# A change to a kernel

A Trainium2 kernel in raw Bass. Each change is traced through the code before it is run; then its result is given, and at the end why.

## The inputs

The reference program's inputs, by name, type and shape:

~~~text
L0_attn_x: float32 [2, 2048, 256]
L0_attn_rms_w: float32 [256]
L0_attn_Wf_w: float32 [256, 256]
L0_attn_Wf_b: float32 [256]
L0_attn_Wzg_w: float32 [256, 256]
L0_attn_Wz_w: float32 [256, 256]
L0_attn_Wga_w: float32 [256, 256]
L0_attn_Wgb_w: float32 [256, 256]
L0_attn_Wout_w: float32 [256, 256]
L0_attn_Wout_b: float32 [256]
L0_ffn_Wr: float32 [256, 4]
L0_ffn_br: float32 [4]
L0_ffn_Wg: float32 [4, 256, 1024]
L0_ffn_Wu: float32 [4, 256, 1024]
L0_ffn_Wd: float32 [4, 1024, 256]
L1_attn_W_in: float32 [1024, 256]
L1_attn_conv_w: float32 [512, 4]
L1_attn_conv_b: float32 [512]
L1_attn_W_x: float32 [160, 512]
L1_attn_W_dt: float32 [512, 128]
L1_attn_b_dt: float32 [512]
L1_attn_A_log: float32 [512, 16]
L1_attn_D: float32 [512]
L1_attn_W_out: float32 [256, 512]
L1_attn_b_out: float32 [256]
L1_ffn_weight: float32 [256, 256]
L1_ffn_bias: float32 [256]
~~~

## The kernel

This version passes the check below. Parts that the changes do not touch are left out, as marked.

~~~python
from contextlib import ExitStack
import concourse.bass as bass
from concourse import mybir
P = 128
B, T, D = 2, 2048, 256
KB = D // P
TILES = B * T // P
TPC = 4
CH = TPC * P
CPB = T // CH
CHUNKS = B * CPB
TPB = T // P
S0 = 256
SB = S0 // P
# ... lines 15 to 17 left out
SLOTS = TILES + NE - 1
ROWS = SLOTS + 1
FILL = 3
# ... lines 21 to 26 stand in the diff
XR = DR + 2 * DS
EPS = 1e-5
PARTS = 3
B_MIX, B_GATE, B_OUT = range(3)
F32 = mybir.dt.float32
# ... lines 32 to 37 left out
AX_X = mybir.AxisListType.X
PROJ_F, PROJ_ZG, PROJ_Z, PROJ_GA, PROJ_GB = range(5)
# ... lines 40 to 44 left out
SOFT_STEPS = 2 * DB
# ... lines 46 to 112 left out
def build(nc, a, out):
    with ExitStack() as ctx:
        def sem(name):
            return ctx.enter_context(nc.semaphore(name))
        def sb(stack, name, shape, dt=F32):
            return stack.enter_context(nc.sbuf_tensor(name, shape, dt))
        sorted_x = nc.dram_tensor("sorted_x", (ROWS * P, WIDE), F32).ap()
# ... lines 120 to 124 left out
        ident = sb(ctx, "ident", [P, P])
        one = sb(ctx, "one", [P, 1])
        w_in = sb(ctx, "w_in", [P, KB, 2 * DI])
        w_x = sb(ctx, "w_x", [P, DB, XR])
# ... lines 129 to 135 stand in the diff
        dest_u = sb(ctx, "dest_u", [P, TILES], U32)
        top_w = sb(ctx, "top_w", [P, TILES])
        idx4 = sb(ctx, "idx4", [P, TPC], U32)
        neg_half = sb(ctx, "neg_half", [P, TILES])
        l0 = ExitStack()
        x_sb = sb(l0, "x_sb", [P, TILES, D])
        w_g = sb(l0, "w_g", [P, NE * KB * FF])
        w_u = sb(l0, "w_u", [P, NE * KB * FF])
        w_d = sb(l0, "w_d", [P, NE * FB * D])
        w0 = sb(l0, "w0", [P, 5, KB, S0])
        wo_f = sb(l0, "wo_f", [P, SB, D])
        wo_b = sb(l0, "wo_b", [P, 3, SB, D], BF16)
# ... lines 148 to 155 stand in the diff
        var0 = sb(l0, "var0", [P, TILES])
        tmp0 = sb(l0, "tmp0", [P, 4, TILES])
        rstd0 = sb(l0, "rstd0", [P, TILES])
        rr0 = sb(l0, "rr0", [P, TILES])
        rt = sb(l0, "rt", [P, 8, TILES, NE])
        rs = sb(l0, "rs", [P, 8, TILES])
# ... lines 162 to 168 left out
        z_sb = sb(l0, "z_sb", [P, SB, CH], BF16)
        og_sb = sb(l0, "og_sb", [P, SB, CH], BF16)
        h_sb = sb(l0, "h_sb", [P, SB, CH], BF16)
        gated = sb(l0, "gated", [P, SB, CH], BF16)
        carry0 = sb(l0, "carry0", [P, SB], BF16)
# ... lines 174 to 179 stand in the diff
        wo_r = f_sb[:].bitcast(F32).rearrange("p s c -> p (s c)").rearrange("p (s d) -> p s d", s=SB)
        xgT = f_sb[:].bitcast(F32).rearrange("p s c -> p (s c)")[:, 0:KB * P].rearrange("p (k t) -> p k t", k=KB)
        silu_g, hid = sg_z, sg_a
        free0 = x_sb[:].rearrange("p t d -> p (t d)")
        xg = free0[:, 0:XG_BUFS * WIDE].rearrange("p (u d) -> p u d", d=WIDE)
# ... lines 185 to 195 left out
        bw_w, bw_t = gated[:].bitcast(F32), wo_f
        bw_a = sb(l0, "bw_a", [P, KB])
# ... lines 198 to 209 left out
        xn2T = [sb(l1, f"xn2T{b}", [P, KB, CH]) for b in range(B)]
# ... lines 211 to 219 left out
        soft = du = xpad[:, :, KC - 1:]
        tap = y_fin = conv_y
# ... lines 222 to 227 stand in the diff
        ld_w1 = sem("ld_w1")
        ld_bw = sem("ld_bw")
# ... lines 230 to 236 left out
        rstd_ready = sem("rstd_ready")
        tile_stats = sem("tile_stats")
# ... lines 239 to 243 left out
        logits_ready = sem("logits_ready")
        shifted = sem("shifted")
# ... lines 246 to 251 stand in the diff
        xr_turned = sem("xr_turned")
        xrT_ready = sem("xrT_ready")
# ... lines 254 to 257 left out
        gated_ready = sem("gated_ready")
        mix_ready = sem("mix_ready")
        mix_added = sem("mix_added")
        mix_stored = sem("mix_stored")
        scattered = sem("scattered")
        eid_ready = sem("eid_ready")
        xg_loaded = [sem(f"xg_loaded{i}") for i in range(XG_BUFS)]
        xm_fetched = [sem(f"xm_fetched{i}") for i in range(POST_BUFS)]
        row_scattered = [sem(f"row_scattered{i}") for i in range(POST_BUFS)]
        x_copied = sem("x_copied")
# ... lines 268 to 271 left out
        xg_turned = sem("xg_turned")
# ... lines 273 to 279 left out
        ye_ready = sem("ye_ready")
        bw_ready = sem("bw_ready")
        bw_turned = sem("bw_turned")
        bwT_ready = sem("bwT_ready")
# ... lines 284 to 336 left out
        def wait_past(eng, semaphore, value):
            if not isinstance(value, int) or value > 0:
                eng.wait_ge(semaphore, value)
        @block.sync
        def _(sp):
# ... lines 342 to 349 stand in the diff
            sp.wait_ge(zero_set, 2)
            for s in range(0, ROWS, FILL):
                sp.dma_start(sorted_x[s * P:(s + FILL) * P, :].rearrange("(n p) d -> p n d", p=P),
                             empty).then_inc(zero_filled, 16)
            for t, name in ((w_g, "w_g"), (w_u, "w_u"), (w_d, "w_d")):
                sp.dma_start(t[:], a[name]).then_inc(ld_moe, 16)
            for t, name in ((w_in, "w_in"), (w_x, "w_x"), (w_dt, "w_dt"), (w_out, "w_out"),
                            (cols1, "cols1"), (negA, "a_log")):
                sp.dma_start(t[:], a[name]).then_inc(ld_w1, 16)
# ... lines 359 to 375 stand in the diff
                load(j)
            for j in range(SLOTS - POST_BUFS, SLOTS):
                sp.wait_ge(row_scattered[j % POST_BUFS], 16 * (j // POST_BUFS + 1))
            sp.sem_inc(layer0_done, 1)
            sp.wait_ge(layer0_done, 5)
            def tiles_of(c):
                lo = c % B * TPB + c // B * TPC
                return slice(lo, lo + TPC)
            def load_xn(c):
                if c > 0:
                    wait_full(sp, c - 3, "XN1")
                sp.dma_start(x_ld[:], x1_xn_t[:, tiles_of(c), D:2 * D]).then_inc(xn2_in, 16)
            def load_x1(c):
                wait_past(sp, out_ready, 2 * c)
                sp.dma_start(x1[:], x1_xn_t[:, tiles_of(c), 0:D]).then_inc(x1_in, 16)
            def store_chunk(c):
                sp.wait_ge(out_ready, 2 * c + 2)
                sp.dma_start(out[:, tiles_of(c), :], g_out[c % B][:]).then_inc(stored, 16)
            def store_c(c):
                wait_freed(sp, c - 1, "BC")
                sp.dma_start(c_rows[c:c + 1, :, :], bc_rows[DS:2 * DS, :]).then_inc(c_stored, 16)
            def load_c(q, m):
                sp.wait_ge(c_stored, 16 * q + 16)
                wait_past(sp, hc_ready, DS * q + 2 * m - 2)
                slot = 2 * m % STATE_BUFS
                src = c_rows[q:q + 1, 2 * m:2 * m + 2, :].broadcast_to([P, 2, CH])
                sp.dma_start(c_bc[:, slot:slot + 2, :], src).then_inc(c_loaded[m % 2], 16)
# ... lines 403 to 418 left out
            for i in range(TPC):
                at = tiles_of(CHUNKS - 1).start + i
                sp.wait_ge(tile_done, i + 1)
                sp.dma_start(out[:, at:at + 1, :], g_out[(CHUNKS - 1) % B][:, i:i + 1, :]).then_inc(stored, 16)
            sp.wait_ge(stored, 16 * (CHUNKS - 1 + TPC))
        @block.gpsimd
        def _(pool):
# ... lines 426 to 428 left out
            pool.memset(ones[:], 1.0).then_inc(set_done, 1)
# ... lines 430 to 442 stand in the diff
                pool.sem_inc(pool_passed, 1)
                for i in range(TPC):
                    pool.indirect_dma_start(
                        sorted_x[:], bass.IndirectOffsetOnAxis(idx4[:, i:i + 1], 0), xn_st[:, i, :], None,
                    ).then_inc(scattered, 16)
            pool.wait_ge(scattered, 16 * TILES)
            def row_id(j):
                return bass.IndirectOffsetOnAxis(xg[:, j % XG_BUFS, D + 1:D + 2].bitcast(U32), 0)
            def fetch(j):
                pool.wait_ge(xg_loaded[j % XG_BUFS], 16 * (j // XG_BUFS + 1))
# ... lines 453 to 465 left out
            pool.wait_ge(x_copied, 16)
# ... lines 467 to 479 left out
            def residual(q, h):
# ... lines 481 to 483 left out
                pool.tensor_tensor(o_st, o_st, x1[:, 2 * h:2 * h + 2, :], ALU.add).then_inc(out_ready, 1)
            def spread_du(q, n):
# ... lines 486 to 488 left out
                pool.tensor_tensor(dbuT[at % DBU_BUFS][:], duT[q % B][:],
                                   bT[q % B][:, :, n:n + 1].broadcast_to([P, TPC, DI]), ALU.mult).then_inc(dbuT_pool, 1)
# ... lines 491 to 519 left out
            for i in range(TPC):
                o_st = g_out[(CHUNKS - 1) % B][:, i, :]
                pool.wait_ge(tile_gated, i + 1)
                pool.wait_ge(x1_in, 16 * CHUNKS)
# ... lines 524 to 530 stand in the diff
                    act.wait_ge(xn_turned, KB * c + k + 1)
                    act.copy(normedT[u][:, k, :], bank[2 * u + k][:]).then_inc(xnT_ready, 1)
            def copy_logits(c, u):
                act.wait_ge(logits_made, c + 1)
                wait_past(act, logits_ready, c - 1)
                act.copy(logitsT[:, u, :], bank[4 + u][0:NE, :]).then_inc(logits_copied, 1)
# ... lines 537 to 541 left out
            def turn_inputs(c):
                for k in range(KB):
                    act.wait_ge(xr_turned, KB * c + k + 1)
                    wait_past(act, proj_ready, 10 * c)
                    act.activation(xT[:, k, :], bank[k][:], ACT.Copy, scale=cols0[:, k, 0:1]).then_inc(xrT_ready, 1)
            def mixer(c, ahead):
                for s in range(SB):
                    r = 10 * c + 5 * s
                    act.wait_ge(proj_ready, r + PROJ_F + 1)
                    wait_past(act, gated_ready, SB * c)
                    act.activation(f_sb[:, s, :], bank[2 + PROJ_F][:], ACT.Sigmoid,
                                   bias=cols0[:, s, 1:2]).then_inc(sig_ready, 1)
# ... lines 554 to 556 left out
                    act.activation(sg_a[:, s, :], bank[2 + PROJ_GA][:], ACT.Sigmoid).then_inc(sig_ready, 1)
# ... lines 558 to 564 stand in the diff
            with act.Fori(1, CHUNKS - 1) as c:
# ... lines 566 to 571 stand in the diff
                act.wait_ge(up_ready, 2 * j + half + 1)
                act.activation(silu_g[:, half, :], bank[1 + 2 * half][:], ACT.Silu).then_inc(silu_ready, 1)
            def turn_hidden(j, half):
                act.wait_ge(hid_turned, 2 * j + half + 1)
                act.copy(hidT[:, half * FB // 2:(half + 1) * FB // 2, :], bank[5 + half][:]).then_inc(hidT_ready, 1)
# ... lines 577 to 580 left out
            def silu_out(j):
# ... lines 582 to 584 left out
                act.activation(ye[:, j % 2, :], bank[7][:, 0:D], ACT.Silu,
                               scale=xg[:, j % XG_BUFS, D:D + 1]).then_inc(ye_ready, 1)
# ... lines 587 to 599 stand in the diff
                turn_hidden(j, 0)
# ... lines 601 to 604 left out
            act.wait_ge(bwT_ready, 1)
            act.sem_inc(layer0_done, 1)
            act.wait_ge(layer0_done, 5)
            def x_half(t, d):
# ... lines 609 to 611 left out
                if d == 0:
                    act.copy(xpad[:, :, 0:KC - 1], halo[b][:]).then_inc(x_padded, 1)
                act.copy(xpad[:, d, KC - 1:], place(t, f"X{d}")[:]).then_inc(x_padded, 1)
                act.wait_ge(x_padded, step + 2)
                act.activation(tap[:, d, :], xpad[:, d, 0:CH], ACT.Copy, scale=cols1[:, d, 0:1]).then_inc(tap_ready, 1)
                if d == DB - 1:
                    act.copy(halo[b][:], xpad[:, :, CH:CH + KC - 1]).then_inc(x_padded, 1)
# ... lines 619 to 634 left out
            def softplus(t, d):
                M, step = place(t, f"DL{d}"), SOFT_STEPS * (t + 1) + 2 * d
                wait_full(act, t, f"DL{d}")
                act.activation(soft[:, d, :], M[:], ACT.Abs, bias=cols1[:, d, KC + 1:KC + 2]).then_inc(soft_step, 1)
# ... lines 639 to 708 left out
        def _(v):
            steps = [0]
            def then(ins):
# ... lines 712 to 724 stand in the diff
                diff, sq = tmp0[:, 2, part], tmp0[:, 3, part]
                then(v.tensor_tensor(mean, me, mo, ALU.add))
                then(v.tensor_scalar(mean, mean, 0.5, None, ALU.mult))
                then(v.tensor_tensor(diff, me, mo, ALU.subtract))
                then(v.scalar_tensor_tensor(diff, diff, 0.25, diff, ALU.mult, ALU.mult))
                then(v.tensor_tensor(sq, qe, qo, ALU.add))
                then(v.scalar_tensor_tensor(var, sq, 1.0 / D, diff, ALU.mult, ALU.add))
                v.tensor_scalar(tmp0[:, 0, part], var, EPS, None, ALU.add).then_inc(stats_ready, 1)
            def normed_tiles(c, u):
                wait_past(v, xn_turned, KB * (c - 1))
                for i in range(TPC):
# ... lines 736 to 757 stand in the diff
                if isinstance(c, int) and c == 0:
                    v.wait_ge(xn_turned, KB * CHUNKS)
                wait_past(v, xr_turned, KB * c)
                for i in range(TPC):
                    t = c * TPC + i
                    ins = v.tensor_scalar(xr_st[:, i, :], x_sb[:, bass.ds(t, 1), :], mean0[:, bass.ds(t, 1)],
# ... lines 764 to 786 stand in the diff
                return x.unsqueeze(1).broadcast_to([P, TILES, NE])
            br, prio = small[:, 0:NE], small[:, NE:2 * NE]
            steps128 = small[:, 2 * NE:2 * NE + TILES]
# ... lines 790 to 795 stand in the diff
            then(v.tensor_reduce(rs[:, 0, :], logits, AX_X, ALU.max))
            v.tensor_tensor(shift, logits, per_tile(rs[:, 0, :]), ALU.subtract).then_inc(shifted, 1)
            then(v.tensor_tensor(eq, logits, per_tile(rs[:, 0, :]), ALU.is_equal))
            then(v.tensor_tensor(eq, eq, per_expert(prio), ALU.mult))
            then(v.tensor_reduce(rs[:, 1, :], eq, AX_X, ALU.max))
# ... lines 801 to 831 left out
            def mixer(c, b, ahead):
# ... lines 833 to 837 left out
                wait_past(v, scattered, 64 * c)
                wait_past(v, mix_added, 2 * c)
# ... lines 840 to 846 left out
                for s in range(SB):
                    r = 10 * c + 5 * s
                    v.wait_ge(proj_ready, r + PROJ_Z + 1)
# ... lines 850 to 863 left out
                    v.tensor_tensor(gated[:, s, :], og_sb[:, s, :], h_sb[:, s, :],
                                    ALU.mult).then_inc(gated_ready, 1)
# ... lines 866 to 868 left out
                for h in range(2):
# ... lines 870 to 872 left out
                    v.tensor_tensor(mix_st[:, 2 * h:2 * h + 2, :],
                                    bank[7 - h][:].rearrange("p (t d) -> p t d", d=D),
                                    xn_st[:, 2 * h:2 * h + 2, 0:D], ALU.add).then_inc(mix_added, 1)
            for b in range(B):
                wait_past(v, gated_ready, SB * CPB * b)
# ... lines 878 to 880 left out
                with v.Fori(CPB * b + 1, CPB * (b + 1) - last) as c:
# ... lines 882 to 896 stand in the diff
                v.tensor_tensor(hid[:, half, :], silu_g[:, half, :], bank[2 + 2 * half][:],
                                ALU.mult).then_inc(hid_ready, 1)
            def residual(j):
                u = j % POST_BUFS
                x1_e, made = row1[:, u, 0:D], 3 * j
                v.wait_ge(ye_ready, j + 1)
# ... lines 903 to 907 left out
                v.tensor_tensor(x1_e, x1_e, xm_in[:, u, 0:D], ALU.add).then_inc(x1_made, 1)
                v.wait_ge(x1_made, j + 1)
                v.bn_stats(st_e[:, u, :], x1_e).then_inc(v_post, 1)
# ... lines 911 to 913 left out
                v.tensor_scalar(mv_e[:, u, 2:3], mv_e[:, u, 1:2], EPS, None, ALU.add).then_inc(var_ready, 1)
            def normed_row(j):
                u = j % POST_BUFS
# ... lines 917 to 924 stand in the diff
                residual(j - 1)
# ... lines 926 to 930 left out
            v.wait_ge(bw_ready, 1)
# ... lines 932 to 941 left out
            def conv(t, d, part):
                M, step = place(t, f"X{d}"), 2 * DB * (t + 1) + 2 * d
                if part == 0:
                    v.wait_ge(tap_ready, DB * (t + 1) + d + 1)
                    v.scalar_tensor_tensor(M[:], M[:], cols1[:, d, KC - 1:KC], tap[:, d, :], ALU.mult,
                                           ALU.add).then_inc(conv_step, 1)
                if part == 1:
                    v.wait_ge(conv_step, step + 1)
                    v.scalar_tensor_tensor(M[:], xpad[:, d, 1:1 + CH], cols1[:, d, 1:2], M[:], ALU.mult,
                                           ALU.add).then_inc(conv_step, 1)
# ... lines 952 to 1024 left out
            for q in range(CHUNKS):
                if q > 1:
                    v.wait_ge(carry_done, DS * (q - 1))
                for u in range(UNITS):
# ... lines 1029 to 1033 left out
                    v.tensor_tensor_scan(h[:, d, :], dA[:, at % DA_BUFS, :], bank[4 + u % 2][:],
                                         carry1[q % B][:, n, d:d + 1], ALU.mult, ALU.add).then_inc(scan_done, 1)
# ... lines 1036 to 1052 left out
                    tile_result(i - 2)
            for i in range(2, TPC):
# ... lines 1055 to 1061 stand in the diff
                for k in range(KB):
                    for i in range(TPC):
                        ins = pe.transpose(bank[2 * u + k][:, i * P:(i + 1) * P],
                                           normed_st[u][:, i, k * P:(k + 1) * P], ident[:])
# ... lines 1066 to 1088 left out
            def ranks():
                pe.wait_ge(onehot_ready, 1)
                pe.wait_ge(set_done, 4)
                n = TILES * NE
                oh = rt[:, 4].rearrange("p t e -> p (t e)")
                pe.matmul(bank[7][:, n:2 * n], tri[:], oh, start=True, stop=True)
                pe.matmul(bank[7][:, 2 * n:3 * n], ones[:], oh, start=True, stop=True).then_inc(ranks_ready, 1)
            def turn_inputs(c):
                pe.wait_ge(xr_ready, c + 1)
                for k in range(KB):
# ... lines 1099 to 1112 stand in the diff
                            pe.wait_ge(sig_ready, 6 * c + 2)
                        if s > 0 and w == PROJ_Z:
                            pe.wait_ge(v_l0, L0_STEPS * c + 5)
                        if s == 0 and w == PROJ_GB:
                            wait_past(pe, mix_added, 2 * c)
                        for k in range(KB):
                            ins = pe.matmul(bank[2 + w][:], w0[:, w, k, s * P:(s + 1) * P], xT[:, k, :],
                                            start=(k == 0), stop=(k == KB - 1))
# ... lines 1121 to 1140 stand in the diff
            pe.wait_ge(ld_w0, 32)
            mixer(0, True)
            with pe.Fori(1, CHUNKS - 1) as c:
                mixer(c, True)
# ... lines 1145 to 1156 stand in the diff
                for n, w in enumerate((w_g, w_u)):
                    for k in range(KB):
                        ins = pe.matmul(bank[1 + 2 * half + n][:], xgT[:, k, :],
                                        w[:, bass.ds(e * (KB * FF) + (k * FF + half * HALF), HALF)],
                                        start=(k == 0), stop=(k == KB - 1))
# ... lines 1162 to 1174 stand in the diff
                    ins = pe.matmul(bank[7][:, 0:D], hidT[:, i, :], w_d[:, bass.ds(e * (FB * D) + i * D, D)],
                                    start=(i == 0), stop=(i == FB - 1))
# ... lines 1177 to 1198 stand in the diff
                down(j - 1, before)
                turn_hidden(j, 0)
# ... lines 1201 to 1208 left out
            def turn_xn2(t, k):
                pe.wait_ge(xn2_in, 16 * (t + 3))
                M = claim(t, f"XN{k}")
# ... lines 1212 to 1214 left out
            def x_half(t, d, k):
                if d == 0 and k == 0:
                    wait_freed(pe, t - 1, "XN1")
                M = claim(t, f"X{d}") if k == 0 else place(t, f"X{d}")
# ... lines 1219 to 1222 left out
            def z_part(t, i, k):
                M = claim(t, f"Z{i}") if k == 0 else place(t, f"Z{i}")
                ins = pe.matmul(M[:], xn2T[(t + 1) % B][:, k, i * P:(i + 1) * P], w_in[:, k, DI:2 * DI], start=(k == 0),
                                stop=(k == KB - 1))
                if k == KB - 1:
                    is_full(ins, t, f"Z{i}")
# ... lines 1229 to 1237 stand in the diff
                if d == 0:
                    pe.wait_ge(y_gated, TPC * t)
                M = claim(t, f"YF{d}")
                for i in range(TPC):
                    ins = pe.transpose(M[:, i * P:(i + 1) * P], zy[(t - 1) % B][:, i, d * P:(d + 1) * P], ident[:])
                is_full(ins, t, f"YF{d}")
            def low_rank(t, name, lo, n, d):
                if d == 0:
                    pe.wait_ge(xc_ready, DB * (t + 1) + DB)
                M = claim(t, name) if d == 0 else place(t, name)
# ... lines 1248 to 1250 left out
            def dt(t, d):
                if d == 0:
                    wait_freed(pe, t, "DT")
                M = claim(t, f"DL{d}")
                is_full(pe.matmul(M[:], w_dt[:, d * P:(d + 1) * P], dt_sb[:], start=True, stop=True), t, f"DL{d}")
            def turn_b(t):
                wait_freed(pe, t, "BC")
                M = claim(t, "BT")
# ... lines 1259 to 1262 left out
            def turn_du(t, d):
                pe.wait_ge(du_ready, DB * (t + 1) + d + 1)
                M = claim(t, f"DUT{d}")
                for i in range(TPC):
                    ins = pe.transpose(M[:, i * P:(i + 1) * P], du[:, d, i * P:(i + 1) * P], ident[:])
                is_full(ins, t, f"DUT{d}")
            def out_proj(t, h, part):
                i, half = divmod(part, 2)
                if h == 0 and part == 0:
# ... lines 1272 to 1281 stand in the diff
                if q + 1 < CHUNKS and u in PE_X:
                    x_half(q, *divmod(PE_X.index(u), KB))
# ... lines 1284 to 1381 left out
            def turn_tile(i):
                pe.wait_ge(y_gated, TPC * (CHUNKS - 1) + i + 1)
                for d in range(DB):
                    ins = pe.transpose(bank[i][:, d * P:(d + 1) * P], zy[(CHUNKS - 1) % B][:, i, d * P:(d + 1) * P],
                                       ident[:])
                ins.then_inc(tile_turned, 1)
            def out_tile(i):
                o, r = bank[TPC + i][:, 0:D], i * P
# ... lines 1390 to 1396 stand in the diff
            turn_tile(0)
# ... lines 1398 to 1403 left out
def kernel(L0_attn_x, L0_attn_rms_w, L0_attn_Wf_w, L0_attn_Wf_b, L0_attn_Wzg_w, L0_attn_Wz_w, L0_attn_Wga_w,
# ... lines 1405 to 1420 left out
    ids = (np.arange(P)[:, None] * TILES + np.arange(TILES)).astype(np.float32)
    arrays = {
        "x": rows(np.asarray(L0_attn_x).reshape(B * T, D)),
        "cols0": np.stack([rows(L0_attn_rms_w), rows(L0_attn_Wf_b)], 2),
        "w_r": rows(L0_ffn_Wr),
# ... lines 1426 to 1432 stand in the diff
        "w_g": experts[0], "w_u": experts[1], "w_d": experts[2],
        "w_in": rows(np.asarray(L1_attn_W_in).T),
        "w_x": rows(np.asarray(L1_attn_W_x).T),
        "w_dt": np.asarray(L1_attn_W_dt).T,
        "w_out": rows(np.asarray(L1_attn_W_out).T),
# ... lines 1438 to 1443 left out
    ins, aps = {}, {}
# ... lines 1445 to 1453 left out
~~~

## The check

Each version is built for the chip and then run in the instruction-level simulator with its race detector on. The run must end, and the outputs must be finite and agree with the reference within bounds. A version can fail by a data race, a semaphore race, a deadlock, NaN or inf, wrong values, a read of memory that it has not written, or a refusal by the build. The simulator fills memory that was never written with NaN and refuses most reads of bytes that still belong to an earlier tile.

## Change 1, to the kernel above

~~~diff
--- before.py
+++ after.py
@@ -21,6 +21,7 @@
 WIDE = D + 2
 TOKENS = B * T
 XG_BUFS = 8
+BW_TILE = 3
 POST_BUFS = 4
 DI, DS, DR, KC = 512, 16, 128, 4
 DB = DI // P
@@ -129,7 +130,7 @@
         w_dt = sb(ctx, "w_dt", [P, DI])
         w_out = sb(ctx, "w_out", [P, DB, D])
         bwT = sb(ctx, "bwT", [P, KB, D])
-        bias_b = sb(ctx, "bias_b", [PARTS, 3, D], BF16)
+        bias_b = sb(ctx, "bias_b", [PARTS, 3, 2, D], BF16)
         ones_b = sb(ctx, "ones_b", [PARTS, P], BF16)
         cols1 = sb(ctx, "cols1", [P, DB, KC + 3])
         negA = sb(ctx, "negA", [P, DB, DS])
@@ -148,8 +149,6 @@
         bias_f = sb(l0, "bias_f", [PARTS, 3 * D + PARTS])
         cols0 = sb(l0, "cols0", [P, 2, 2])
         w_r = sb(l0, "w_r", [P, KB, NE])
-        tri = sb(l0, "tri", [P, P])
-        ones = sb(l0, "ones", [P, P])
         small = sb(l0, "small", [P, 2 * NE + 2 * TILES + SLOTS + 1])
         st0 = sb(l0, "st0", [P, TILES, 6])
         mean0 = sb(l0, "mean0", [P, TILES])
@@ -174,6 +173,7 @@
         sg_z = sb(l0, "sg_z", [P, SB, CH])
         sg_a = sb(l0, "sg_a", [P, SB, CH])
         mix_st = rt[:].rearrange("p k t e -> p (k t e)").rearrange("p (t d) -> p t d", d=D)
+        tri, ones = (z_sb[:].bitcast(F32)[:, s, 0:P] for s in range(SB))
         empty = sg_a[:].rearrange("p s c -> p (s c)")[:, 0:FILL * WIDE].rearrange("p (t d) -> p t d", d=WIDE)
         normed_st, normedT = [xn_st, xr_st], [xT, sg_z]
         logitsT = rt[0:NE].rearrange("p k t e -> p (k t e)").rearrange("p (u t) -> p u t", t=CH)
@@ -222,6 +222,7 @@
         l1.close()
         bank = [ctx.enter_context(nc.psum_tensor(f"bank{i}", [P, 512], F32)) for i in range(8)]
         ld_x = [sem(f"ld_x{c}") for c in range(CHUNKS)]
+        ld_first = sem("ld_first")
         ld_small = sem("ld_small")
         ld_w0 = sem("ld_w0")
         ld_moe = sem("ld_moe")
@@ -246,6 +247,7 @@
         exp_ready = sem("exp_ready")
         onehot_ready = sem("onehot_ready")
         ranks_ready = sem("ranks_ready")
+        split_step = sem("split_step")
         split_ready = sem("split_ready")
         st_ready = sem("st_ready")
         xr_ready = sem("xr_ready")
@@ -342,8 +344,10 @@
             for c in range(CHUNKS):
                 sp.dma_start(x_sb[:, c * TPC:(c + 1) * TPC, :],
                              a["x"][:, c * TPC:(c + 1) * TPC, :]).then_inc(ld_x[c], 16)
-            for t, name in ((cols0, "cols0"), (w_r, "w_r"), (tri, "tri"), (small, "small"), (bias_f, "bias_f"),
-                            (ident, "ident")):
+                if c == 1:
+                    for t, name in ((ident, "ident"), (w_r, "w_r")):
+                        sp.dma_start(t[:], a[name]).then_inc(ld_first, 16)
+            for t, name in ((cols0, "cols0"), (tri, "tri"), (small, "small"), (bias_f, "bias_f")):
                 sp.dma_start(t[:], a[name]).then_inc(ld_small, 16)
             sp.dma_start(w0[:], a["w0"]).then_inc(ld_w0, 16)
             sp.dma_start(wo_f[:], a["wo"]).then_inc(ld_w0, 16)
@@ -359,17 +363,20 @@
             for c in range(CHUNKS):
                 sp.wait_ge(ld_x[c], 16)
             sp.dma_start(x_mix_t[:, :, 0:D], x_sb[:]).then_inc(x_copied, 16)
-            with sp.Fori(0, CHUNKS) as c:
+            def store_mixed(c):
                 sp.wait_ge(mix_added, 2 * c + 2)
                 sp.dma_start(x_mix_t[:, bass.ds(c * TPC, TPC), D:2 * D], mix_st).then_inc(mix_stored, 16)
+            with sp.Fori(0, CHUNKS - 1) as c:
+                store_mixed(c)
+            def load(j):
+                sp.dma_start(xg[:, j % XG_BUFS, :], sorted_x[j * P:(j + 1) * P, :]).then_inc(xg_loaded[j % XG_BUFS], 16)
+            sp.wait_ge(scattered, 16 * TILES)
+            sp.wait_ge(x_copied, 16)
+            for j in range(XG_BUFS):
+                load(j)
+            store_mixed(CHUNKS - 1)
             sp.wait_ge(mix_ready, 2 * CHUNKS)
             sp.dma_start(bw_w, a["bw_w"]).then_inc(ld_bw, 16)
-            sp.wait_ge(scattered, 16 * TILES)
-            sp.wait_ge(x_copied, 16)
-            def load(j):
-                sp.dma_start(xg[:, j % XG_BUFS, :], sorted_x[j * P:(j + 1) * P, :]).then_inc(xg_loaded[j % XG_BUFS], 16)
-            for j in range(XG_BUFS):
-                load(j)
             for j in range(XG_BUFS, SLOTS):
                 gone = j - XG_BUFS
                 sp.wait_ge(row_scattered[gone % POST_BUFS], 16 * (gone // POST_BUFS + 1))
@@ -430,13 +437,39 @@
             pool.memset(one[:], 1.0).then_inc(set_done, 1)
             pool.memset(ones_b[:], 1.0).then_inc(set_done, 1)
             pool.wait_ge(set_done, 4)
+            steps = [0]
+            def then(ins):
+                steps[0] += 1
+                ins.then_inc(split_step, 1)
+                pool.wait_ge(split_step, steps[0])
+            def split_output():
+                pool.wait_ge(ld_w0, 32)
+                then(pool.tensor_copy(wo_b[:, 0], wo_f[:]))
+                then(pool.tensor_tensor(wo_r, wo_f[:], wo_b[:, 0], ALU.subtract))
+                then(pool.tensor_copy(wo_b[:, 1], wo_r))
+                then(pool.tensor_tensor(wo_r, wo_r, wo_b[:, 1], ALU.subtract))
+                pool.tensor_copy(wo_b[:, 2], wo_r).then_inc(split_ready, 1)
+            def split_biases():
+                pool.wait_ge(ld_small, 16 * 4)
+                biases, taken = bias_f[:, 0:3 * D].rearrange("p (b d) -> p b d", d=D), bias_f[:, 3 * D:]
+                for k in range(PARTS - 1):
+                    part, less = (bias_b[:, :, half, :] for half in range(2))
+                    then(pool.tensor_copy(part, biases))
+                    then(pool.tensor_tensor(less, part, taken[:, k:k + 1].unsqueeze(2).broadcast_to([PARTS, PARTS, D]),
+                                            ALU.mult))
+                    then(pool.tensor_tensor(biases, biases, less, ALU.add))
+                for half in range(2):
+                    pool.tensor_copy(bias_b[:, :, half, :], biases).then_inc(split_ready, 1)
             quarter = TILES // 4
             for k in range(4):
                 part = slice(k * quarter, (k + 1) * quarter)
                 pool.wait_ge(stats_ready, k // 2 + 1)
                 pool.tensor_tensor(rstd0[:, part], tmp0[:, 0, part], neg_half[:, part], ALU.pow).then_inc(rstd_ready, 1)
+                if k == 1:
+                    split_output()
             pool.wait_ge(stats_ready, 3)
             pool.tensor_tensor(rr0[:], tmp0[:, 1, :], neg_half[:], ALU.pow).then_inc(rstd_ready, 1)
+            split_biases()
             pool.wait_ge(zero_filled, 16 * (ROWS // FILL))
             with pool.Fori(0, CHUNKS) as c:
                 pool.wait_ge(st_ready, c + 1)
@@ -524,7 +557,6 @@
                 pool.tensor_tensor(o_st, o_st, x1[:, i, :], ALU.add).then_inc(tile_done, 1)
         @block.scalar
         def _(act):
-            act.wait_ge(ld_small, 16 * 6)
             def turn_normed(c, u):
                 wait_past(act, logits_made, c - 1)
                 for k in range(KB):
@@ -558,7 +590,9 @@
                 if ahead:
                     turn_inputs(c + 1)
             act.wait_ge(zero_filled, 16 * (ROWS // FILL))
+            act.wait_ge(ld_small, 16 * 4)
             turn_inputs(0)
+            act.wait_ge(split_ready, 1)
             act.wait_ge(shifted, 1)
             act.activation(rt[:, 2], rt[:, 1], ACT.Exp).then_inc(exp_ready, 1)
             mixer(0, True)
@@ -566,6 +600,8 @@
                 mixer(c, True)
             mixer(CHUNKS - 1, False)
             def turn_in(j):
+                if j == 0:
+                    act.wait_ge(gated_ready, SB * (CHUNKS - 1) + 1)
                 act.wait_ge(xg_turned, j + 1)
                 act.copy(xgT, bank[0][:, 0:D]).then_inc(xgT_ready, 1)
             def gate(j, half):
@@ -587,13 +623,14 @@
             turn_in(0)
             gate(0, 0)
             gate(0, 1)
-            act.wait_ge(bw_turned, 1)
-            act.copy(bwT[:], bank[7][:].rearrange("p (k o) -> p k o", k=KB)).then_inc(bwT_ready, 1)
             turn_in(1)
             turn_hidden(0, 0)
             for j in range(1, SLOTS):
                 gate(j, 0)
                 turn_hidden(j - 1, 1)
+                if j == BW_TILE:
+                    act.wait_ge(bw_turned, 1)
+                    act.copy(bwT[:], bank[7][:].rearrange("p (k o) -> p k o", k=KB)).then_inc(bwT_ready, 1)
                 gate(j, 1)
                 if j + 1 < SLOTS:
                     turn_in(j + 1)
@@ -712,13 +749,13 @@
                 steps[0] += 1
                 ins.then_inc(v0, 1)
                 v.wait_ge(v0, steps[0])
+            def tile_sums(c):
+                v.wait_ge(ld_x[c], 16)
+                for t in range(c * TPC, (c + 1) * TPC):
+                    v.bn_stats(st0[:, t:t + 1, :], x_sb[:, t:t + 1, :]).then_inc(tile_stats, 1)
             def statistics(i):
                 lo = i * TILES // 2
                 part = slice(lo, lo + TILES // 2)
-                for t in range(lo, lo + TILES // 2):
-                    if t % TPC == 0:
-                        v.wait_ge(ld_x[t // TPC], 16)
-                    v.bn_stats(st0[:, t:t + 1, :], x_sb[:, t:t + 1, :]).then_inc(tile_stats, 1)
                 v.wait_ge(tile_stats, lo + TILES // 2)
                 me, qe, mo, qo = (st0[:, part, k] for k in (1, 2, 4, 5))
                 mean, var = mean0[:, part], var0[:, part]
@@ -736,22 +773,29 @@
                     t = c * TPC + i
                     v.tensor_scalar(normed_st[u][:, i, 0:D], x_sb[:, bass.ds(t, 1), :], mean0[:, bass.ds(t, 1)],
                                     rstd0[:, bass.ds(t, 1)], ALU.subtract, ALU.mult).then_inc(xn_ready, 1)
+            half = CHUNKS // 2
+            for c in range(half):
+                tile_sums(c)
             statistics(0)
-            for c in range(CHUNKS // 2):
-                if c == 2:
-                    statistics(1)
-                if c % 2 == 0:
-                    v.wait_ge(rstd_ready, c // 2 + 1)
+            tile_sums(half)
+            for c in range(2):
+                v.wait_ge(rstd_ready, 1)
+                normed_tiles(c, c)
+            for c in range(half + 1, CHUNKS):
+                tile_sums(c)
+            statistics(1)
+            v.wait_ge(rstd_ready, 2)
+            for c in range(2, half):
                 normed_tiles(c, c % 2)
             v.wait_ge(rstd_ready, 3)
-            normed_tiles(4, 0)
-            normed_tiles(5, 1)
+            for c in range(half, half + 2):
+                normed_tiles(c, c % 2)
             v.wait_ge(rstd_ready, 4)
             then(v.tensor_tensor(tmp0[:, 2, :], rstd0[:], rstd0[:], ALU.mult))
             then(v.tensor_tensor(tmp0[:, 2, :], tmp0[:, 2, :], var0[:], ALU.mult))
             v.tensor_scalar(tmp0[:, 1, :], tmp0[:, 2, :], EPS, None, ALU.add).then_inc(stats_ready, 1)
-            normed_tiles(6, 0)
-            normed_tiles(7, 1)
+            for c in range(half + 2, CHUNKS):
+                normed_tiles(c, c % 2)
             v.wait_ge(rstd_ready, 5)
             then(v.tensor_tensor(rr0[:], rr0[:], rstd0[:], ALU.mult))
             def scaled_tiles(c):
@@ -764,23 +808,6 @@
                                           rr0[:, bass.ds(t, 1)], ALU.subtract, ALU.mult)
                 ins.then_inc(xr_ready, 1)
             scaled_tiles(0)
-            v.wait_ge(ld_w0, 32)
-            then(v.tensor_copy(wo_b[:, 0], wo_f[:]))
-            then(v.tensor_tensor(wo_r, wo_f[:], wo_b[:, 0], ALU.subtract))
-            then(v.tensor_copy(wo_b[:, 1], wo_r))
-            then(v.tensor_tensor(wo_r, wo_r, wo_b[:, 1], ALU.subtract))
-            v.tensor_copy(wo_b[:, 2], wo_r).then_inc(split_ready, 1)
-            v.wait_ge(ld_small, 16 * 6)
-            biases, own = bias_f[:, 0:3 * D], bias_f[:, 3 * D:]
-            parts = [t[0:PARTS].rearrange("p s c -> p (s c)")[:, 0:3 * D] for t in (gated, og_sb, h_sb)]
-            for k in range(PARTS):
-                then(v.tensor_copy(parts[k], biases))
-                if k < PARTS - 1:
-                    then(v.tensor_tensor(biases, biases, parts[k], ALU.subtract))
-            then(v.tensor_scalar(biases, parts[0], own[:, 0:1], None, ALU.mult))
-            then(v.scalar_tensor_tensor(biases, parts[1], own[:, 1:2], biases, ALU.mult, ALU.add))
-            v.scalar_tensor_tensor(bias_b[:].rearrange("p b d -> p (b d)"), parts[2], own[:, 2:3], biases,
-                                   ALU.mult, ALU.add).then_inc(split_ready, 1)
             def per_tile(x):
                 return x.unsqueeze(2).broadcast_to([P, TILES, NE])
             def per_expert(x):
@@ -790,6 +817,7 @@
             slot_no = small[0:1, 2 * NE + TILES:2 * NE + TILES + SLOTS + 1]
             ids = small[:, 2 * NE + TILES + SLOTS + 1:]
             logits, shift, ex, eq, oh, tot, cum = (rt[:, k] for k in range(7))
+            v.wait_ge(ld_small, 16 * 4)
             v.wait_ge(logits_ready, CHUNKS)
             then(v.tensor_tensor(logits, bank[7][:, 0:TILES * NE].rearrange("p (t e) -> p t e", e=NE),
                                  per_expert(br), ALU.add))
@@ -882,15 +910,6 @@
                     mixer(c, b, True)
                 if last:
                     mixer(CHUNKS - 1, b, False)
-            v.wait_ge(ld_bw, 16)
-            then(v.tensor_reduce(bw_a[:], bw_w, AX_X, ALU.add, apply_absolute_value=True))
-            then(v.tensor_scalar(bw_a[:], bw_a[:], 1.0 / D, None, ALU.mult))
-            then(v.tensor_scalar(bw_t[:], bw_w, 0.0, None, ALU.is_ge))
-            then(v.tensor_scalar(bw_t[:], bw_t[:], 2.0, -1.0, ALU.mult, ALU.add))
-            for k in range(KB):
-                then(v.scalar_tensor_tensor(bw_t[:, k, :], bw_t[:, k, :], bw_a[:, k:k + 1], bw_w[:, k, :],
-                                            ALU.mult, ALU.subtract))
-            v.tensor_tensor(bw_t[:], bw_t[:], bw_w, ALU.add).then_inc(bw_ready, 1)
             v.wait_ge(ld_w1, 16 * 6)
             def hidden(j, half):
                 v.wait_ge(silu_ready, 2 * j + half + 1)
@@ -917,8 +936,19 @@
                 v.wait_ge(rstd1_ready, j + 1)
                 v.tensor_scalar(row1[:, u, D:2 * D], row1[:, u, 0:D], mv_e[:, u, 0:1], mv_e[:, u, 3:4], ALU.subtract,
                                 ALU.mult).then_inc(row_ready, 1)
+            def binary_weights():
+                v.wait_ge(ld_bw, 16)
+                then(v.tensor_reduce(bw_a[:], bw_w, AX_X, ALU.add, apply_absolute_value=True))
+                then(v.tensor_scalar(bw_a[:], bw_a[:], 1.0 / D, None, ALU.mult))
+                then(v.tensor_scalar(bw_t[:], bw_w, 0.0, None, ALU.is_ge))
+                then(v.tensor_scalar(bw_t[:], bw_t[:], 2.0, -1.0, ALU.mult, ALU.add))
+                for k in range(KB):
+                    then(v.scalar_tensor_tensor(bw_t[:, k, :], bw_t[:, k, :], bw_a[:, k:k + 1], bw_w[:, k, :],
+                                                ALU.mult, ALU.subtract))
+                v.tensor_tensor(bw_t[:], bw_t[:], bw_w, ALU.add).then_inc(bw_ready, 1)
             hidden(0, 0)
             hidden(0, 1)
+            binary_weights()
             for j in range(1, SLOTS):
                 hidden(j, 0)
                 hidden(j, 1)
@@ -1055,7 +1085,7 @@
                 tile_result(i)
         @block.tensor
         def _(pe):
-            pe.wait_ge(ld_small, 16 * 6)
+            pe.wait_ge(ld_first, 32)
             def turn_normed(c, u):
                 pe.wait_ge(xn_ready, TPC * c + TPC)
                 wait_past(pe, xnT_ready, KB * (c - 1))
@@ -1099,14 +1129,19 @@
                     for i in range(TPC):
                         ins = pe.transpose(bank[k][:, i * P:(i + 1) * P], xr_st[:, i, k * P:(k + 1) * P], ident[:])
                     ins.then_inc(xr_turned, 1)
+            def turn_in(j):
+                pe.wait_ge(xg_loaded[j % XG_BUFS], 16 * (j // XG_BUFS + 1))
+                for k in range(KB):
+                    ins = pe.transpose(bank[0][:, k * P:(k + 1) * P], xg[:, j % XG_BUFS, k * P:(k + 1) * P], ident[:])
+                ins.then_inc(xg_turned, 1)
             def mixer(c, ahead):
                 pe.wait_ge(xrT_ready, KB * c + KB)
                 for s in range(SB):
                     if s == 0:
                         wait_past(pe, gated_ready, SB * c)
-                    elif isinstance(c, int) and c == 0:
-                        ranks()
                     for w in range(5):
+                        if isinstance(c, int) and c == 0 and s == 0 and w == PROJ_Z:
+                            ranks()
                         if s > 0 and w == PROJ_F:
                             pe.wait_ge(sig_ready, 6 * c + 1)
                         if s > 0 and w == PROJ_ZG:
@@ -1121,20 +1156,23 @@
                         ins.then_inc(proj_ready, 1)
                 if ahead:
                     turn_inputs(c + 1)
+                else:
+                    turn_in(0)
                 if isinstance(c, int) and c == 0:
-                    pe.wait_ge(split_ready, 2)
+                    pe.wait_ge(split_ready, 3)
                 pe.wait_ge(gated_ready, SB * c + SB)
                 for h in range(2):
                     if h == 0:
                         wait_past(pe, mix_added, 2 * c - 1)
+                    pe.matmul(bank[7 - h][:], ones_b[:], bias_b[:, B_MIX].rearrange("p h d -> p (h d)"), start=True,
+                              stop=False)
                     for i in range(2):
                         o = bank[7 - h][:, i * D:(i + 1) * D]
-                        pe.matmul(o, ones_b[:], bias_b[:, B_MIX, :], start=True, stop=False)
                         t = (2 * h + i) * P
                         for s in range(SB):
                             for part in range(3):
                                 ins = pe.matmul(o, gated[:, s, t:t + P], wo_b[:, part, s, :], start=False,
-                                                stop=(s == SB - 1 and part == 2))
+                                                stop=(i == 1 and s == SB - 1 and part == 2))
                     ins.then_inc(mix_ready, 1)
             turn_inputs(0)
             turn_logits(CHUNKS - 1, (CHUNKS - 1) % 2)
@@ -1145,12 +1183,6 @@
             mixer(CHUNKS - 1, False)
             pe.wait_ge(ld_moe, 48)
             pe.wait_ge(eid_ready, 1)
-            pe.wait_ge(mix_added, 2 * CHUNKS)
-            def turn_in(j):
-                pe.wait_ge(xg_loaded[j % XG_BUFS], 16 * (j // XG_BUFS + 1))
-                for k in range(KB):
-                    ins = pe.transpose(bank[0][:, k * P:(k + 1) * P], xg[:, j % XG_BUFS, k * P:(k + 1) * P], ident[:])
-                ins.then_inc(xg_turned, 1)
             def up(j, e, half):
                 if half == 0:
                     pe.wait_ge(xgT_ready, j + 1)
@@ -1162,13 +1194,15 @@
                 ins.then_inc(up_ready, 1)
             def turn_hidden(j, half):
                 pe.wait_ge(hid_ready, 2 * j + half + 1)
+                if j == 0:
+                    pe.wait_ge(mix_added, 2 * CHUNKS)
                 for i in range(FB // 2):
                     ins = pe.transpose(bank[5 + half][:, i * P:(i + 1) * P], hid[:, half, i * P:(i + 1) * P],
                                        ident[:])
                 ins.then_inc(hid_turned, 1)
             def down(j, e):
                 pe.wait_ge(hidT_ready, 2 * j + 2)
-                if j == 0:
+                if j == BW_TILE - 1:
                     pe.wait_ge(bwT_ready, 1)
                 wait_past(pe, ye_ready, j)
                 for i in range(FB):
@@ -1177,22 +1211,25 @@
                 ins.then_inc(down_ready, 1)
             def expert(j):
                 return pe.value_load(eid[0:1, bass.ds(j, 1)], min_val=0, max_val=NE - 1)
-            turn_in(0)
+            def turn_bw():
+                pe.wait_ge(bw_ready, 1)
+                pe.wait_ge(ye_ready, BW_TILE - 1)
+                for k in range(KB):
+                    for o in range(KB):
+                        ins = pe.transpose(bank[7][:, k * D + o * P:k * D + (o + 1) * P],
+                                           bw_t[:, o, k * P:(k + 1) * P], ident[:])
+                ins.then_inc(bw_turned, 1)
             e = expert(0)
             up(0, e, 0)
             up(0, e, 1)
-            pe.wait_ge(bw_ready, 1)
-            for k in range(KB):
-                for o in range(KB):
-                    ins = pe.transpose(bank[7][:, k * D + o * P:k * D + (o + 1) * P],
-                                       bw_t[:, o, k * P:(k + 1) * P], ident[:])
-            ins.then_inc(bw_turned, 1)
             turn_in(1)
             turn_hidden(0, 0)
             for j in range(1, SLOTS):
                 before, e = e, expert(j)
                 up(j, e, 0)
                 turn_hidden(j - 1, 1)
+                if j == BW_TILE:
+                    turn_bw()
                 up(j, e, 1)
                 if j + 1 < SLOTS:
                     turn_in(j + 1)
@@ -1229,9 +1266,11 @@
             def gate_half(t, h, i):
                 M = claim(t, f"G{h}") if i == 0 else place(t, f"G{h}")
                 o, r = M[:, i * D:(i + 1) * D], (2 * h + i) * P
-                pe.matmul(o, ones_b[:], bias_b[:, B_GATE, :], start=True, stop=False)
+                if i == 0:
+                    pe.matmul(M[:], ones_b[:], bias_b[:, B_GATE].rearrange("p h d -> p (h d)"), start=True, stop=False)
                 for k in range(KB):
-                    ins = pe.matmul(o, xn2T[t % B][:, k, r:r + P], bwT[:, k, :], start=False, stop=(k == KB - 1))
+                    ins = pe.matmul(o, xn2T[t % B][:, k, r:r + P], bwT[:, k, :], start=False,
+                                    stop=(i == 1 and k == KB - 1))
                 if i == 1:
                     is_full(ins, t, f"G{h}")
             def turn_y(t, d):
@@ -1272,10 +1311,11 @@
                     wait_freed(pe, t, "YF3")
                 M = claim(t, f"OUT{h}") if part == 0 else place(t, f"OUT{h}")
                 o, r = M[:, i * D:(i + 1) * D], (2 * h + i) * P
-                if half == 0:
-                    pe.matmul(o, ones_b[:], bias_b[:, B_OUT, :], start=True, stop=False)
+                if part == 0:
+                    pe.matmul(M[:], ones_b[:], bias_b[:, B_OUT].rearrange("p h d -> p (h d)"), start=True, stop=False)
                 for d in range(2 * half, 2 * half + 2):
-                    ins = pe.matmul(o, y_fin[:, d, r:r + P], w_out[:, d, :], start=False, stop=(d == DB - 1))
+                    ins = pe.matmul(o, y_fin[:, d, r:r + P], w_out[:, d, :], start=False,
+                                    stop=(part == 3 and d == DB - 1))
                 if part == 3:
                     is_full(ins, t, f"OUT{h}")
             def slot(q, u):
@@ -1390,7 +1430,7 @@
                 if TPC + i in (BANK_A, BANK_B):
                     pe.wait_ge(freed[TPC + i], count[TPC + i])
                 pe.wait_ge(tile_copied, i + 1)
-                pe.matmul(o, ones_b[:], bias_b[:, B_OUT, :], start=True, stop=False)
+                pe.matmul(o, ones_b[:], bias_b[:, B_OUT, 0, :], start=True, stop=False)
                 for d in range(DB):
                     ins = pe.matmul(o, y_fin[:, d, r:r + P], w_out[:, d, :], start=False, stop=(d == DB - 1))
                 ins.then_inc(tile_out, 1)
@@ -1426,7 +1466,7 @@
         "tri": np.triu(np.ones((P, P), np.float32), 1),
         "small": np.concatenate([spread(L0_ffn_br), spread(consts), ids], 1),
         "bias_f": np.concatenate([np.broadcast_to(np.concatenate([np.asarray(c) for c in (
-            L0_attn_Wout_b, L1_ffn_bias, L1_attn_b_out)]), (PARTS, 3 * D)), np.eye(PARTS, dtype=np.float32)], 1),
+            L0_attn_Wout_b, L1_ffn_bias, L1_attn_b_out)]), (PARTS, 3 * D)), -np.tri(PARTS, PARTS, -1, dtype=np.float32)], 1),
         "ident": np.eye(P, dtype=np.float32),
         "w0": np.stack(wt, 1),
         "wo": rows(np.asarray(L0_attn_Wout_w).T),
~~~

### Trace

1. Hunks in order.
 - `BW_TILE = 3`.
 - `bias_b` becomes [3, 3, 2, 256] BF16.
 - `tri` and `ones` stop being tensors and become F32 views of `z_sb`, one per `s`.
 - New semaphores `ld_first` and `split_step`.
 - Sync: `ident` and `w_r` count on `ld_first`, and `ld_small` now covers four loads; the `xg` loads move ahead of the last `store_mixed`.
 - Pool: takes over `split_output` and `split_biases`.
 - Scalar: waits moved; `turn_in(0)` gains a `gated_ready` wait; the `bwT` copy moves to j = 3.
 - Vector: statistics reordered, splits removed, `binary_weights` placed after `hidden(0, 1)`.
 - Tensor: `ranks()` moves before `PROJ_Z`; `turn_in(0)` moves into `mixer(CHUNKS-1)`; the `mix_added` wait moves to `turn_hidden`; `turn_bw` runs at j = 3; one 512-wide bias matmul per bank.
 - Host: `-np.tri(3, 3, -1)` replaces the identity.

2. Space. `bias_b` grows from 1536 to 3072 bytes and layer 0 loses two 512-byte tensors, so layer 0 gains 512 bytes and layer 1 gains 1536. Allocations are left out, so no total can be formed.

3. `tri` and `ones` in `z_sb`. A row of `z_sb` is 512 BF16, or 256 F32, and 128 are taken, so the views fit. Writers are the DMA and `pool.memset(ones[:], 1.0)`. Could the mixer overwrite them before `ranks()` reads? The Vector mixer handles Z after `v.wait_ge(proj_ready, r + PROJ_Z + 1)`, value 3 at c = 0, s = 0. PE issues F, ZG, `ranks()`, then Z. The Trainium skill says matmuls complete in program order, so count 3 follows both rank matmuls. The write of `z_sb` itself is in left-out lines, but its input is that Z bank. `ones` is covered by `set_done` 4. For `tri`, PE waits only `ld_first`; however `onehot_ready` comes from Vector after `v.wait_ge(ld_small, 16 * 4)`, and the four loads are counted 16 each.

4. Does `ranks()` placed earlier form a cycle? It needs `onehot_ready`; Vector needs `logits_ready` 8. Scalar does `turn_inputs(0)`, waits `split_ready` 1, then Exp. PE issued `turn_inputs(0)` and the last logits before `mixer(0)`. Pool's first split waits for `ld_w0` and `stats_ready` 1 only. No edge returns to `ranks()`. It writes bank 7, while F and ZG use banks 2 and 3.

5. Removed early waits. PE uses `ident` and `w_r` first, both on `ld_first` 32. The printed Scalar copies before `turn_inputs(0)` read PSUM only; `cols0` is first read in `turn_inputs`, behind the new `ld_small` 64. `small` is read by Vector after its own 64 wait, and `bias_f` by Pool after 64.

6. Statistics. `statistics(0)` waits `tile_stats` 16 with only chunks 0 to 3 issued; `statistics(1)` waits 32 with all eight issued. Chunks 0 and 1 are tiles 0 to 7, quarter 0, `rstd_ready` 1. Chunks 2 and 3 wait 2, chunks 4 and 5 wait 3, chunks 6 and 7 wait 4. Pool computes k = 0 and 1, then splits, then k = 2 and 3 after `stats_ready` 2. Is there a cycle through the split? `ld_w0` is issued by sync before `zero_set` is awaited, so the split needs nothing from Vector's later work.

7. `split_output` on Pool. `wo_r` is F32 over `f_sb`, 512 words, matching SB·D. All operands are SBUF, so Pool may touch them. The Trainium skill warns that consecutive Pool instructions are no barrier across cores; every dependent pair has `then`, which waits on `split_step`. Scalar's first `f_sb` write follows `split_ready` 1. Could a bias copy supply that first increment? Both come from Pool, each core works its instructions in order, and `split_biases` is preceded by its own completed `then` steps. The first increment is therefore the `wo_b[:, 2]` copy.

8. `split_biases` by hand. Partition 0 has `taken` 0, 0, and ends with the rounded bias. Partition 1 has -1 at k = 0, so b minus part 0 is rounded. Partition 2 has -1 at both, so both earlier parts are removed. `less` is minus a BF16 value or zero, exact in BF16. Shapes are [3, 3, 256], and `[3, 1, 1]` broadcasts to that. `biases` is completed by `then` before both final copies, which write separate halves. PE waits 3 = 1 + 2. The old scratch in `gated`, `og_sb` and `h_sb` goes away.

9. Wide bias matmul. `[3, 512]` BF16 moves into one bank, 512 F32 columns. Its start clears the bank's bits and sets all 512 columns; later matmuls with `start=False` add to either half. No second start lands in the bank. `stop` moves to the last matmul, and the Trainium skill states that `last_mm` has no effect. In `out_proj`, part 0 is the bias, and parts 0, 1 and 2, 3 fill the two halves. `gate_half` does the same at i = 0. `out_tile` keeps a 256-wide form with index 0.

10. Early `xg` loads. They write floats 0 to 2063 of `x_sb`, tiles 0 to 8, in chunks 0 to 2. Sync waits `scattered` 512, which needs `st_ready` 8, and also `x_copied`. Vector's printed `x_sb` reads of those chunks are long past. Does PE blocking in `turn_in(0)` stall the scatter? PE has issued every projection of chunk 7. `mix_added` reads `xn_st` after `mix_ready`; whether chunk 7's `st_ready` precedes that is in left-out lines, but the same `xn_st` contents feed the scatter and the addition, so nothing requires a later signal. Sync's loop needs only `mix_added` 14, from chunk 6.

11. Bank and buffer reuse for tile 0. `turn_in(0)` writes bank 0, whose Scalar reads ended by `xrT_ready` 16, awaited at the head of `mixer(7)`. `xgT` takes 256 F32, exactly `f_sb` row s = 0; Scalar waits `gated_ready` 2·7+1 = 15, which follows row 0's use. `up(0)` writes banks 1 to 4 after `gated_ready` 16, so projection consumers are done. `turn_hidden(0, 0)` writes bank 5 after `mix_added` 16; bank 6 follows it, and bank 7 comes later in `down`.

12. `bw`. Sync issues `bw_w` into `gated` after `mix_ready` 16, so PE's reads have ended. `bw_t` is `wo_f`, last read by Pool's split, which PE awaited in chunk 0. Vector's wait for `ld_bw` depends only on `mix_ready` and `mix_added`, both earlier.

13. Tile 3. PE: `up(3,0)`, `turn_hidden(2,1)`, `turn_bw` with `bw_ready` 1 and `ye_ready` 2, then `up(3,1)`, `turn_in(4)`, `down(2)`. Before it only `down(0)` and `down(1)` used bank 7, and both silus are counted. Scalar copies bank 7 between `turn_hidden(2,1)` and `gate(3,1)`, and `down(2)` waits `bwT_ready`. The position of `silu_out` is left out, but `ye_ready` 2 needs only `down(1)`, issued in PE's trip 2. This closes provided Scalar does that silu before its trip 3 copy, as the order around `turn_hidden` suggests.

14. Weighing. No printed line fails. The riskiest new access is `tri` and `ones` under `z_sb`; the in-order count behind `r + PROJ_Z + 1` closes it. Next is `xgT` over `f_sb`, closed by `gated_ready` 15. Residual doubt lies in the space total and the unseen places of `st_ready` and `silu_out`. The forecast is a pass.

Verdict before the run: it passes the check (chance of passing: 82 in 100).

### Result

The version passed the check.

## Why change 1 passed

A near version was refused by the build:

~~~text
ValueError: I-485: Engine Pool is invalid for TensorScalarPtr instruction. Must be DVE. A scalar_tensor_tensor runs only on the Vector engine (DVE), and the compiler refuses the program. Use nc.vector.scalar_tensor_tensor
  line 1488, in kernel: build(nc, aps, out)
  line 431, in build: @block.gpsimd
  line 470, in _: split_biases()
  line 457, in split_biases: then(pool.scalar_tensor_tensor(biases, bias_b[:, :, 0, :], taken[:, k:k + 1], biases, ALU.mult,
~~~

From that version to this one:

~~~diff
--- before.py
+++ after.py
@@ -454,7 +454,9 @@
                 biases, taken = bias_f[:, 0:3 * D].rearrange("p (b d) -> p b d", d=D), bias_f[:, 3 * D:]
                 for k in range(PARTS - 1):
-                    then(pool.tensor_copy(bias_b[:, :, 0, :], biases))
-                    then(pool.scalar_tensor_tensor(biases, bias_b[:, :, 0, :], taken[:, k:k + 1], biases, ALU.mult,
-                                                   ALU.add))
+                    part, less = (bias_b[:, :, half, :] for half in range(2))
+                    then(pool.tensor_copy(part, biases))
+                    then(pool.tensor_tensor(less, part, taken[:, k:k + 1].unsqueeze(2).broadcast_to([PARTS, PARTS, D]),
+                                            ALU.mult))
+                    then(pool.tensor_tensor(biases, biases, less, ALU.add))
                 for half in range(2):
                     pool.tensor_copy(bias_b[:, :, half, :], biases).then_inc(split_ready, 1)
@@ -1158,5 +1160,5 @@
                     turn_in(0)
                 if isinstance(c, int) and c == 0:
-                    pe.wait_ge(split_ready, 2)
+                    pe.wait_ge(split_ready, 3)
                 pe.wait_ge(gated_ready, SB * c + SB)
                 for h in range(2):
~~~

The version moves the bias split from Vector to Pool, and that could most easily have broken on the choice of instruction. Vector's old code ended in `v.scalar_tensor_tensor`. The near version kept that form in `then(pool.scalar_tensor_tensor(biases, bias_b[:, :, 0, :], taken[:, k:k + 1], biases, ALU.mult,`, and the build refused it: "Engine Pool is invalid for TensorScalarPtr instruction. Must be DVE". The rule comes from the message.

Here the work is two `pool.tensor_tensor` calls. The first multiplies `part` by `taken[:, k:k + 1]` broadcast to [3, 3, 256] and writes `less`; the second adds `less` to `biases`. Kept lines of the kernel already use that form on Pool, as in `bT[q % B][:, :, n:n + 1].broadcast_to([P, TPC, DI]), ALU.mult)`. `less` borrows the second half of `bias_b` as scratch, and the last two copies overwrite both halves.

The same edit corrects the wait. `split_ready` rises once for `wo_b[:, 2]` and twice for the bias halves, so `pe.wait_ge(split_ready, 3)` covers all three. With 2, PE could have read the second half before its copy was done. That is not run, since the build stopped first.

On a chip. No chip run of this version is shown, and a pass in the simulator leaves that open.

The trace in hindsight. The forecast was right. One step is false in a detail that changes nothing: step 12 says that Vector's wait for `ld_bw` depends only on `mix_ready` and `mix_added`, but sync now issues that load behind its waits on `scattered` and `x_copied` too. Tile 0's `xg` load stands behind the same two waits, so they are over before `binary_weights()` starts. Step 8 decided it for the values, the broadcast shape and the count 3 = 1 + 2. Step 7 closed Pool legality on "All operands are SBUF", which covers memory only. No step asked whether Pool may run each moved instruction, the point on which the near version was refused, so the risk was closed only in part. Step 2 could form no space total, step 10 rested on the unseen place of `st_ready`, and step 13 on that of `silu_out`. The pass settles these three for the simulator: the kernel fits, and neither order deadlocks.

To carry over. When work moves from Vector to Pool, check that each instruction exists on Pool, `scalar_tensor_tensor` above all, and not only that its operands lie in SBUF. Then recount the increments against the consumer's wait.
